# A change to a kernel

A Trainium2 kernel in raw Bass. Each change is traced through the code before it is run; then its result is given, and at the end why.

## The inputs

The reference program's inputs, by name, type and shape:

~~~text
x: float32 [3125, 32]
src: int32 [100000]
dst: int32 [100000]
edge_attr_4: float32 [100000, 4]
L0_gnn_W1: float32 [64, 64]
L0_gnn_b1: float32 [64]
L0_gnn_W2: float32 [64, 128]
L0_gnn_b2: float32 [128]
L0_gnn_W3: float32 [128, 64]
L0_gnn_b3: float32 [64]
L0_gnn_W4: float32 [64, 32]
L0_gnn_b4: float32 [32]
L2_gnn_weight: float32 [32, 32]
L2_gnn_bias: float32 [32]
L3_gnn_Wl1: float32 [32, 256]
L3_gnn_Wr1: float32 [32, 256]
L3_gnn_att1: float32 [8, 32]
L3_gnn_b1: float32 [32]
L3_gnn_g1: float32 [32]
L3_gnn_be1: float32 [32]
L3_gnn_Wl2: float32 [32, 256]
L3_gnn_Wr2: float32 [32, 256]
L3_gnn_att2: float32 [8, 32]
L3_gnn_b2: float32 [32]
L3_gnn_g2: float32 [32]
L3_gnn_be2: float32 [32]
L3_gnn_Wl3: float32 [32, 256]
L3_gnn_Wr3: float32 [32, 256]
L3_gnn_att3: float32 [8, 32]
L3_gnn_b3: float32 [32]
L3_gnn_g3: float32 [32]
L3_gnn_be3: float32 [32]
~~~

## The kernel

This version passes the check below. Parts that the changes do not touch are left out, as marked.

~~~python
from contextlib import ExitStack
import numpy as np
import concourse.bass as bass
from concourse import mybir
ALU = mybir.AluOpType
ACT = mybir.ActivationFunctionType
AX = mybir.AxisListType
F32 = mybir.dt.float32
BF16 = mybir.dt.bfloat16
I32 = mybir.dt.int32
P = 128
N = 3125
C = 32
E = 100000
W = -(-N // P)
LAST = N - (W - 1) * P
BLOCK = 256
BLOCKS = -(-E // BLOCK)
STEPS = -(-(BLOCKS + W - 1) // 8) * 8
SLOTS = 2 * STEPS
G = SLOTS // 8
HALF = G // 2
ROWS = 4
NO_NODE = 8191
HID = 64
H = 8
HC = H * C
LAYERS = 3
JB = 16
SG = SLOTS // JB
BIG = 1e30
EPS = 1e-5
TAB = C + 3 * C // 2
ZC = HC + H
DVE_SLOTS = 5
NT = -(-(W * P) // 512)
YT = -(-2 * W // 4)
assert G % 2 == 0 and SLOTS % JB == 0 and SG % 4 == 0
def build(nc, x, edge_blocks, L0, W_gcn, b_gcn, gat, out):
    with ExitStack() as ctx:
        def sb(name, shape, dt=F32):
            return ctx.enter_context(nc.sbuf_tensor(name, shape, dt))
        def sem(name):
            return ctx.enter_context(nc.semaphore(name))
        ps = ctx.enter_context(nc.psum_tensor("ps", [P, 8, 512], F32))
        table = nc.dram_tensor("table", [W * P, TAB], F32).ap()
        turned_dram = nc.dram_tensor("turned_dram", [G, P, 8 * P], BF16).ap()
        xs_dram = nc.dram_tensor("xs_dram", [G, P, 8 * C], F32).ap()
        X = sb("X", [P, W, C])
# ... lines 50 to 180 left out
        turned_kept, xs_kept, xs_copied = sem("turned_kept"), sem("xs_kept"), sem("xs_copied")
        lin_copied, prod_made, prod_summed = sem("lin_copied"), sem("prod_made"), sem("prod_summed")
        x_turned = sem("x_turned")
        xT_copied = sem("xT_copied")
# ... lines 185 to 207 left out
        def pipelined(eng, both, front, back):
            front(0, 0)
            with eng.Fori(0, HALF - 1) as i:
                both((i, 1), (i, 0))
                both((i + 1, 0), (i, 1))
            both((HALF - 1, 1), (HALF - 1, 0))
            back(HALF - 1, 1)
# ... lines 215 to 235 left out
        def weigh(eng, b, lo, hi):
            return eng.tensor_tensor(
                px[b][:, lo:hi, 0:HC].rearrange("p j (h c) -> p j h c", h=H),
                px[b][:, lo:hi, HC:HC + H].unsqueeze(3).broadcast_to([P, hi - lo, H, C]),
                xs[:, b, lo:hi, :].unsqueeze(2).broadcast_to([P, hi - lo, H, C]), ALU.mult)
        def pool_weighs(pool, l):
            def group(i, b):
                g = l * G + 2 * i + b
                pool.wait_ge(p_made, 2 * g + 2)
                pool.wait_ge(xs_in[b], 16 * (l * HALF + i + 1))
                weigh(pool, b, DVE_SLOTS, 8).then_inc(px_made_pool, 1)
            with pool.Fori(0, HALF) as i:
                group(i, 0)
                group(i, 1)
# ... lines 250 to 270 left out
        def window_of(eng, code, k):
            return nc.s_assert_within(eng.snap((code >> (5 * k)) & 31), 0, W - 1,
                                      skip_runtime_bounds_check_because="DVE clamps the windows that it packs")
        def load_windows(sp, which, i, b):
            done = which * G + 2 * i + b
            sp.wait_ge(xd_summed, done + 1)
            code = sp.value_load(packed[0:1, bass.ds(2 * i + b, 1)], min_val=0, max_val=(1 << 20) - 1)
            for k in range(4):
                w = window_of(sp, code, k)
                sp.dma_start(xwin[:, b, k, :], table[bass.ds(w * P, P), C:TAB].bitcast(BF16)
                             ).then_inc(xwin_in[b], 16)
        def sp_pass0(sp):
            sp.wait_ge(table_stored, 16)
            def group(i, b):
                load_windows(sp, 0, i, b)
                sp.wait_ge(turned_made, 2 * i + b + 1)
                sp.dma_start(turned_dram[bass.ds(2 * i + b, 1), :, :].rearrange("a p c -> (a p) c"),
                             turned[:, b, :]).then_inc(turned_stored[b], 16)
                sp.wait_ge(turned_stored[b], 16 * (i + 1))
                sp.sem_inc(turned_kept, 1)
# ... lines 291 to 297 left out
            def group(i, b):
                load_windows(sp, l + 1, i, b)
                sp.dma_start(turned[:, b, :], turned_dram[bass.ds(2 * i + b, 1), :, :].rearrange("a p c -> (a p) c")
                             ).then_inc(turned_in[b], 16)
                sp.wait_ge(xs_copied, l * G + 2 * i + b + 3)
                sp.dma_start(xs_dram[bass.ds(2 * i + b, 1), :, :].rearrange("a p c -> (a p) c"),
                             xs[:, b, :, :].rearrange("p j c -> p (j c)")).then_inc(xs_stored[b], 16)
                sp.wait_ge(xs_stored[b], 16 * (l * HALF + i + 1))
                sp.sem_inc(xs_kept, 1)
# ... lines 307 to 309 left out
        def sp_sum_side(sp, l):
            sp.wait_ge(x_turned, (l + 2) * G + 2)
            def group(i, b):
                sp.wait_ge(px_made, l * G + 2 * i + b + 1)
                sp.wait_ge(px_made_pool, l * G + 2 * i + b + 1)
                sp.dma_start(xs[:, b, :, :].rearrange("p j c -> p (j c)"),
                             xs_dram[bass.ds(2 * i + b, 1), :, :].rearrange("a p c -> (a p) c")
                             ).then_inc(xs_in[b], 16)
            with sp.Fori(0, HALF) as i:
                group(i, 0)
                group(i, 1)
        def store_table(sp, n):
            sp.wait_ge(table_ready, n + 1)
            sp.dma_start(table.rearrange("(w p) c -> p w c", p=P), tab[:, :, :]).then_inc(table_stored, 16)
# ... lines 324 to 365 left out
            def front(i, b):
                g = 2 * i + b
                act.wait_ge(hot_turned, g + 1)
                act.wait_ge(turned_kept, g + 1)
                act.activation(turned[:, b, :], ps[:, 0:2, :].rearrange("p k c -> p (k c)"), ACT.Copy
                               ).then_inc(turned_made, 1)
            def front2(i, b):
                act.wait_ge(x_turned, 2 * i + b + 3)
                act.activation(xT[:, b, :], ps[:, 3, :], ACT.Copy).then_inc(xT_copied, 1)
            def back(i, b):
                g = 2 * i + b
                act.wait_ge(h1_summed, g + 1)
                act.activation(h1, ps[:, 4, :], ACT.Relu, bias=bcol[:, 0:1]).then_inc(h1_made, 1)
            def back2(i, b):
                g = 2 * i + b
                act.wait_ge(h2_summed, g + 1)
                act.activation(h2, ps[:, 5:7, :].rearrange("p k c -> p (k c)"), ACT.Relu, bias=bcol[:, 1:2]
                               ).then_inc(h2_made, 1)
            def both(f, k):
                front(*f)
                back(*k)
                back2(*k)
                front2(*f)
            pipelined(act, both, lambda i, b: (front(i, b), front2(i, b)), lambda i, b: (back(i, b), back2(i, b)))
        def pair(b, k):
            n = 2 + 2 * ((4 * b + k) % 3)
            return ps[:, n:n + 2, :]
        def act_gather_side(act, l):
            base = (l + 1) * G
            def front(i, b):
                g = 2 * i + b
                act.wait_ge(gathered[b], 128 * ((3 + l) * HALF + i + 1))
                act.wait_ge(xs_kept, l * G + g + 1)
                act.activation(xs[:, b, :, :], rows[:, b, :, 0:C], ACT.Copy).then_inc(xs_copied, 1)
                act.wait_ge(x_turned, base + g + 3)
                act.activation(xT[:, b, :], ps[:, b, :], ACT.Copy).then_inc(xT_copied, 1)
            def back(i, b):
                for k in range(4):
                    act.wait_ge(z_summed, l * 4 * G + 8 * i + 4 * b + k + 1)
                    act.activation(lin[:, b, 2 * k:2 * k + 2, :], pair(b, k)[:, :, HC:ZC], ACT.Copy
                                   ).then_inc(lin_copied, 1)
            def both(f, k):
                back(*k)
                front(*f)
            pipelined(act, both, front, back)
        def act_sum_side(act, l):
            act.wait_ge(back_copied, (l + 1) * SG // 4)
            def group(i, b):
                act.wait_ge(agg_summed, (3 + l) * G + 2 * i + b - 1)
                sl = bass.ds(16 * i + 8 * b, 8)
                act.activation(px[b][:, :, HC:HC + H], logit[:, sl, :], ACT.Exp).then_inc(p_made, 1)
                act.activation(px[b][:, :, HC + H:HC + 2 * H], endmax[:, sl, :], ACT.Copy).then_inc(p_made, 1)
            with act.Fori(0, HALF) as i:
                group(i, 0)
                group(i, 1)
        def act_small(act, n, rows_):
            act.wait_ge(small_turned, n + 1)
            for k in range(NT):
                c = min(512, W * P - 512 * k)
                act.activation(nodeT[0:rows_, 512 * k:512 * k + c], ps[0:rows_, k, 0:c], ACT.Copy
                               ).then_inc(small_copied, 1)
        def act_root(act, n):
            act.wait_ge(root_asked, n + 1)
            act.activation(root[:, 0:powers[n].shape[1]], powers[n], ACT.Sqrt).then_inc(root_done, 1)
        @block.scalar
        def _(act):
            for dst, srcw in weights:
                act.dma_start(dst, srcw).then_inc(weights_in, 16)
            for n in range(2 * SG // 4):
                act.wait_ge(flags_turned, n + 1)
                tile = (newF, newR)[n // (SG // 4)]
                k = n % (SG // 4)
                act.activation(tile[:, 4 * k:4 * k + 4, :].rearrange("p g e -> p (g e)"), ps[:, n % 8, :], ACT.Copy
                               ).then_inc(flags_copied, 1)
            act_pass0(act)
            act_small(act, 0, HID)
            for n in range(4):
                act_root(act, n)
            act_small(act, 1, C)
            act_root(act, 4)
            for l in range(LAYERS):
                act_small(act, 2 + l, C)
                act_gather_side(act, l)
                act.wait_ge(logit_made, (l + 1) * G)
                view = logit[:, :, :].rearrange("p (j g) h -> p g j h", j=JB)
                def stage_order(n):
                    for k in range(4):
                        ins = act.activation(staged[:, n % 2, k * P:(k + 1) * P].rearrange("p (j h) -> p j h", h=H),
                                             view[:, 4 * n + k, :, :], ACT.Copy)
                    ins.then_inc(order_staged, 1)
                stage_order(0)
                stage_order(1)
                for n in range(SG // 4):
                    act.wait_ge(order_turned, l * (SG // 4) + n + 1)
                    if n + 2 < SG // 4:
                        stage_order(n + 2)
                    act.activation(order1[:, 4 * n:4 * n + 4, :].rearrange("p g e -> p (g e)"), ps[:, n % 4, :],
                                   ACT.Copy).then_inc(order_copied, 1)
                act_sum_side(act, l)
                act.wait_ge(exp_asked, l + 1)
                act.activation(selfcol[:, 0:2, :, :], selfcol[:, 0:2, :, :], ACT.Exp).then_inc(exp_done, 1)
                for n in range(YT):
                    c = min(4, 2 * W - 4 * n) * P
                    act.wait_ge(y_turned, l * YT + n + 1)
                    act.activation(yT[:, 512 * n:512 * n + c], ps[:, 1 + n % 6, 0:c], ACT.Copy).then_inc(y_copied, 1)
                act_root(act, 5 + l)
            act_root(act, 5 + LAYERS)
        def pe_dst_rows(pe, b, bank):
            for j in range(8):
                q = 64 * (j % 2) + C
                for s in range(3):
                    mm = pe.matmul(ps[q:q + C, bank, (j // 2) * P:(j // 2 + 1) * P],
                                   xwin[:, b, j // 2, s * C:(s + 1) * C], turned[:, b, j * P:(j + 1) * P],
                                   start=(s == 0), stop=(s == 2))
            mm.then_inc(xd_summed, 1)
        def pe_src_rows(pe, b, bank):
            for j in range(8):
                q = 64 * (j % 2)
                for s in range(3):
                    mm = pe.matmul(ps[q:q + C, bank, (j // 2) * P:(j // 2 + 1) * P],
                                   rowparts[b][:, j, 2 * C + s * C:2 * C + (s + 1) * C], identb[:, :],
                                   start=(s == 0), stop=(s == 2))
            mm.then_inc(x_turned, 1)
        def pe_pass0(pe):
            def front_a(i, b):
                pe.wait_ge(hot_made, 2 * i + b + 1)
                for j in range(8):
                    mm = pe.transpose(ps[:, j // 4, (j % 4) * P:(j % 4 + 1) * P], hot[:, b, j, :], ident[:, :])
                mm.then_inc(hot_turned, 1)
            def front_b(i, b):
                pe.wait_ge(turned_made, 2 * i + b + 1)
                pe.wait_ge(xwin_in[b], 64 * (i + 1))
                pe_dst_rows(pe, b, 3)
            def front_c(i, b):
                pe.wait_ge(gathered[b], 128 * (i + 1))
                pe_src_rows(pe, b, 3)
            def back_a(i, b):
                g = 2 * i + b
                pe.wait_ge(xT_copied, g + 1)
                pe.sem_inc(begun_pe, 1)
                for q in range(2):
                    mm = pe.matmul(ps[64 * q:64 * q + 64, 4, :], w1[64 * q:64 * q + 64, :], xT[64 * q:64 * q + 64, b, :],
                                   start=True, stop=True)
                mm.then_inc(h1_summed, 1)
            def back_b(i, b):
                pe.wait_ge(h1_made, 2 * i + b + 1)
                for q in range(2):
                    mm = pe.matmul(ps[:, 5 + q, :], w2[64 * q:64 * q + 64, :], h1[64 * q:64 * q + 64, :],
                                   start=True, stop=True)
                mm.then_inc(h2_summed, 1)
            def back_c(i, b):
                pe.wait_ge(h2_made, 2 * i + b + 1)
                for j in range(8):
                    at = (j % 2) * 512 + (j // 2) * P
                    mm = pe.matmul(ps[:, 7, j * HID:(j + 1) * HID], h2[:, at:at + P], w3[:, :], start=True, stop=True)
                mm.then_inc(h3_summed, 1)
            def back_d(i, b):
                pe.wait_ge(h3_made, 2 * i + b + 1)
                pe.wait_ge(acc_added, 8 * i + 4 * b + 1)
                for j in range(8):
                    k = j // 2
                    mm = pe.matmul(ps[:, 2, k * (HID + 1):(k + 1) * (HID + 1)], hot[:, b, j, :], h3[:, j, :],
                                   start=(j % 2 == 0), stop=(j % 2 == 1))
                mm.then_inc(agg_summed, 1)
            def both(f, k):
                front_a(*f)
                back_a(*k)
                front_b(*f)
                back_b(*k)
                front_c(*f)
                back_c(*k)
                back_d(*k)
            pipelined(pe, both, lambda i, b: (front_a(i, b), front_b(i, b), front_c(i, b)),
                      lambda i, b: (back_a(i, b), back_b(i, b), back_c(i, b), back_d(i, b)))
        def pe_gcn(pe, pas):
            base = pas * G
            def group(i, b):
                g = base + 2 * i + b
                if pas == 1:
                    pe.wait_ge(srchot_made, 4 * i + 2 * b + 2)
                    for j in range(8):
                        pe.matmul(ps[:, 7, 0:W], srchot[:, b, j, 0:P], srchot[:, b, j, P:P + W],
                                  start=False, stop=False, skip_group_check=True)
                pe.wait_ge(hot_made, g + 1)
                pe.wait_ge(gathered[b], 128 * (pas * HALF + i + 1))
                pe.wait_ge(acc_added, 4 * g - 3)
                for j in range(8):
                    k = j // 2
                    mm = pe.matmul(ps[:, b, k * 3 * C:(k + 1) * 3 * C], hotb[:, b, j, :],
                                   rowparts[b][:, j, 2 * C:5 * C],
                                   start=(j % 2 == 0), stop=(j % 2 == 1))
                mm.then_inc(agg_summed, 1)
            if pas == 1:
                pe.wait_ge(zeros_made, 1)
                pe.wait_ge(srchot_made, 2)
                pe.matmul(ps[:, 7, 0:W], zeros[:, 0:P], zeros[:, 0:W], start=True, stop=False, skip_group_check=True)
            with pe.Fori(0, HALF) as i:
                group(i, 0)
                group(i, 1)
            if pas == 1:
                pe.matmul(ps[:, 7, 0:W], zeros[:, 0:P], zeros[:, 0:W], start=False, stop=True,
                          skip_group_check=True).then_inc(degree_summed, 1)
        def pe_gather_side(pe, l):
            base = (l + 1) * G
            def front_a(i, b):
                pe.wait_ge(turned_in[b], 16 * (l * HALF + i + 1))
                pe.wait_ge(xwin_in[b], 64 * ((l + 1) * HALF + i + 1))
                pe_dst_rows(pe, b, b)
            def front_b(i, b):
                pe.wait_ge(gathered[b], 128 * ((3 + l) * HALF + i + 1))
                pe_src_rows(pe, b, b)
            def back(i, b):
                pe.wait_ge(xT_copied, base + 2 * i + b + 1)
                for k in range(4):
                    n = l * 4 * G + 8 * i + 4 * b + k
                    pe.wait_ge(prod_made, n + 1)
                    for q in range(2):
                        mm = pe.matmul(pair(b, k)[:, q, 0:ZC], xT[64 * q:64 * q + 64, b, k * P:(k + 1) * P],
                                       wcat[l][64 * q:64 * q + 64, :], start=True, stop=True)
                    mm.then_inc(z_summed, 1)
            def both(f, k):
                front_a(*f)
                back(*k)
                front_b(*f)
            pe.wait_ge(zn_read, (l + 1) * W)
            pipelined(pe, both, lambda i, b: (front_a(i, b), front_b(i, b)), back)
        def pe_order(pe, l):
            for n in range(SG // 4):
                if n >= 4:
                    pe.wait_ge(order_copied, l * (SG // 4) + n - 3)
                pe.wait_ge(order_staged, l * (SG // 4) + n + 1)
                for k in range(4):
                    mm = pe.transpose(ps[:, n % 4, k * P:(k + 1) * P], staged[:, n % 2, k * P:(k + 1) * P], ident[:, :])
                mm.then_inc(order_turned, 1)
            for k in range(2):
                pe.wait_ge(carry_asked, 4 * l + 2 * k + 1 + 2)
                pe.transpose(ps[0:1, 4, 0:P], carrycol[:, 2 * k:2 * k + 1], ident[:, :]).then_inc(carry_turned, 1)
                pe.wait_ge(carry_asked, 4 * l + 2 * k + 2 + 2)
                pe.transpose(ps[:, 5, 0:1], carry[0:1, 2 * k + 1, :], ident[0:1, 0:1]).then_inc(carry_turned, 1)
            pe.wait_ge(back_asked, l + 1)
            for n in range(SG // 4):
                if n >= 4:
                    pe.wait_ge(back_copied, l * (SG // 4) + n - 3)
                for k in range(4):
                    mm = pe.transpose(ps[:, n % 4, k * P:(k + 1) * P], order1[:, 4 * n + k, :], ident[:, :])
                mm.then_inc(back_turned, 1)
        def pe_sum_side(pe, l):
            def group(i, b):
                g = l * G + 2 * i + b
                pe.wait_ge(hot_made, 3 * G + g + 1)
                pe.wait_ge(px_made, g + 3)
                pe.wait_ge(px_made_pool, g + 3)
                pe.wait_ge(acc_added, 12 * G + 4 * g - 3)
                for j in range(8):
                    mm = pe.matmul(ps[:, 4 * b + j // 2, 0:HC + 2 * H], hot[:, b, j, :], px[b][:, j, :],
                                   start=(j % 2 == 0), stop=(j % 2 == 1))
                mm.then_inc(agg_summed, 1)
            with pe.Fori(0, HALF) as i:
                group(i, 0)
                group(i, 1)
        def pe_small(pe, n, src_, cols, weight):
            pe.wait_ge(small_asked, n + 1)
            for w in range(W):
                mm = pe.transpose(ps[0:cols, w // 4, (w % 4) * P:(w % 4 + 1) * P], src_[:, w, 0:cols], ident[:, :])
            mm.then_inc(small_turned, 1)
            pe.wait_ge(small_copied, NT * (n + 1))
            if weight is not None:
                for w in range(W):
                    mm = pe.matmul(out_at(w), nodeT[0:cols, w * P:(w + 1) * P], weight, start=True, stop=True)
                mm.then_inc(small_summed, 1)
        def out_at(w):
            return ps[:, 7, w * C:(w + 1) * C] if w < 16 else ps[:, 0, (w - 16) * C:(w - 15) * C]
        def pe_self_sums(pe, l):
            for w in range(W):
                if w >= 8:
                    pe.wait_ge(zn_read, l * W + w - 7)
                pe.matmul(ps[:, w % 8, 0:ZC], nodeT[0:C, w * P:(w + 1) * P], wsum[l][:, :],
                          start=True, stop=True).then_inc(zn_summed, 1)
        def pe_attention_out(pe, l):
            pe.wait_ge(y_asked, l + 1)
            for n in range(YT):
                if n >= 6:
                    pe.wait_ge(y_copied, l * YT + n - 5)
                for k in range(4 * n, min(4 * n + 4, 2 * W)):
                    w, t = k // 2, k % 2
                    mm = pe.transpose(ps[:, 1 + n % 6, (k % 4) * P:(k % 4 + 1) * P], ysum[:, w, t * P:(t + 1) * P],
                                      ident[:, :])
                mm.then_inc(y_turned, 1)
            pe.wait_ge(y_copied, (l + 1) * YT)
            for w in range(W):
                for t in range(2):
                    mm = pe.matmul(out_at(w), yT[:, (2 * w + t) * P:(2 * w + t + 1) * P], wstk[l][:, t, :],
                                   start=(t == 0), stop=(t == 1))
            mm.then_inc(y_summed, 1)
            for s in range(2):
                pe.wait_ge(bn_asked, 2 * l + s + 1)
                for w in range(W):
                    mm = pe.matmul(ps[:, 1 + s, 0:C], ones[:, :], rest[:, w, :], start=(w == 0), stop=(w == W - 1))
                mm.then_inc(bn_summed, 1)
        @block.tensor
        def _(pe):
            pe.sem_inc(xd_summed, 2)
            pe.sem_inc(x_turned, 2)
            pe.sem_inc(turned_kept, 2)
            pe.sem_inc(xs_kept, 2)
            pe.sem_inc(xs_copied, 2)
            pe.sem_inc(prod_made, 2)
            pe.sem_inc(acc_added, 1)
            pe.wait_ge(consts_made, 6)
            pe.wait_ge(counts_made, 1)
            pe.matmul(ps[:, 0, 0:W - 1], ones[:, :], win[:, 0, 1:W], start=True, stop=True).then_inc(counts_summed, 1)
            pe.wait_ge(blocks_floated, 1)
            for g in range(4):
                for rp in range(2):
                    for k in range(4):
                        r, hf = 2 * rp + k // 2, k % 2
                        at = r * BLOCK + hf * P
                        mm = pe.transpose(ps[:, 2 * g + rp, k * P:(k + 1) * P], blocks_f[:, g, at:at + P], ident[:, :])
                    mm.then_inc(slots_turned, 1)
            pe.wait_ge(flags_spread, 1)
            for n in range(2 * SG // 4):
                spread = spreads[n // (SG // 4)].rearrange("p g j h -> p g (j h)")
                if n >= 8:
                    pe.wait_ge(flags_copied, n - 7)
                for k in range(4):
                    mm = pe.transpose(ps[:, n % 8, k * P:(k + 1) * P], spread[:, 4 * (n % (SG // 4)) + k, :], ident[:, :])
                mm.then_inc(flags_turned, 1)
            pe.wait_ge(flags_copied, 2 * SG // 4)
            for k in range(2):
                pe.wait_ge(carry_asked, 1)
                pe.transpose(ps[0:1, k, 0:P], anyreset[:, k:k + 1], ident[:, :]).then_inc(carry_turned, 1)
            pe.wait_ge(carry_asked, 2)
            pe.wait_ge(weights_made, 1)
            pe_pass0(pe)
            pe_small(pe, 0, acc, HID, w4[:, :])
            pe_gcn(pe, 1)
            pe_gcn(pe, 2)
            pe_small(pe, 1, T1, C, wg[:, :])
            for l in range(LAYERS):
                pe_small(pe, 2 + l, X, C, None)
                pe_self_sums(pe, l)
                pe_gather_side(pe, l)
                pe_order(pe, l)
                pe_sum_side(pe, l)
                pe_attention_out(pe, l)
        def wide(ap, cols):
            return ap.unsqueeze(2).broadcast_to([ap.shape[0], ap.shape[1], cols])
        def down(ap, k):
            return ap.unsqueeze(1).broadcast_to([ap.shape[0], k, ap.shape[1]])
        @block.vector
        def _(v):
            chain = [0]
            def link(ins):
                chain[0] += 1
                ins.then_inc(linked, 1)
                v.wait_ge(linked, chain[0])
            def tt(o, a, b, op):
                link(v.tensor_tensor(o, a, b, op))
            def ts(o, a, s1, s2, op0, op1=ALU.bypass):
                link(v.tensor_scalar(o, a, s1, s2, op0, op1))
            def stt(o, a, s_, b, op0, op1):
                link(v.scalar_tensor_tensor(o, a, s_, b, op0, op1))
            def cp(o, a):
                link(v.tensor_copy(o, a))
            asked = [0]
            def rsqrt():
                x_ = powers[asked[0]]
                asked[0] += 1
                v.sem_inc(root_asked, 1)
                v.wait_ge(root_done, asked[0])
                r_, t_ = root[:, 0:x_.shape[1]], root[:, C:C + x_.shape[1]]
                link(v.reciprocal(r_, r_))
                tt(t_, x_, r_, ALU.mult)
                tt(t_, t_, r_, ALU.mult)
                ts(t_, t_, -0.5, 1.5, ALU.mult, ALU.add)
                tt(x_, r_, t_, ALU.mult)
            def layernorm(of):
                mean, var = nodecol[:, 1, :], nodecol[:, 2, :]
                link(v.tensor_reduce(mean, of, AX.X, ALU.add))
                ts(mean, mean, 1.0 / C, None, ALU.mult)
                tt(T2[:, :, :], of, wide(mean, C), ALU.subtract)
                tt(rest[:, :, :], T2[:, :, :], T2[:, :, :], ALU.mult)
                link(v.tensor_reduce(var, rest[:, :, :], AX.X, ALU.add))
                ts(var, var, 1.0 / C, EPS, ALU.mult, ALU.add)
                rsqrt()
                tt(X[:, :, :], T2[:, :, :], wide(var, C), ALU.mult)
            def give_table(of):
                hi, mid, lo = (tabparts[:, :, (2 + k) * C:(3 + k) * C] for k in range(3))
                cp(tab[:, :, 0:C], of)
                cp(hi, of)
                tt(T2[:, :, :], of, hi, ALU.subtract)
                cp(mid, T2[:, :, :])
                tt(T2[:, :, :], T2[:, :, :], mid, ALU.subtract)
                cp(lo, T2[:, :, :])
                v.sem_inc(table_ready, 1)
            def out_parts():
                return [(slice(0, 16), ps[:, 7, :].rearrange("p (w c) -> p w c", c=C)),
                        (slice(16, W), ps[:, 0, 0:(W - 16) * C].rearrange("p (w c) -> p w c", c=C))]
            def make_hot(i, b, to):
                v.tensor_tensor(to[:, b, :, :], wide(dloc[:, bass.ds(16 * i + 8 * b, 8)], P),
                                down(iota[:, :], 8), ALU.is_equal).then_inc(hot_made, 1)
            def stage(pas, i, b):
                v.wait_ge(gathered[b], 128 * (pas * HALF + i + 1))
                v.tensor_copy(idx[:, b, :], src[:, bass.ds(16 * i + 8 * b + 16, 8)]).then_inc(idx_ready, 1)
            def add_steps(pas, i, b, banks, cols):
                g = pas * G + 2 * i + b
                v.wait_ge(agg_summed, g + 1)
                code = v.value_load(packed[0:1, bass.ds(2 * i + b, 1)], min_val=0, max_val=(1 << 20) - 1)
                for k in range(4):
                    w = window_of(v, code, k)
                    at = acc[:, bass.ds(w, 1), 0:cols].rearrange("p a c -> p (a c)")
                    v.wait_ge(acc_added, 4 * g + k + 1)
                    v.tensor_tensor(at, at, banks[k], ALU.add).then_inc(acc_added, 1)
            v.sem_inc(px_made_pool, 2)
            v.sem_inc(px_made, 2)
            v.memset(dst_i[:, (BLOCKS // P) * BLOCK:], NO_NODE).then_inc(x_zeroed, 1)
            v.memset(X[:, W - 1, :], 0.0).then_inc(x_zeroed, 1)
            v.memset(zeros[:, :], 0.0).then_inc(zeros_made, 1)
            v.wait_ge(edges_in, 32)
            v.wait_ge(x_zeroed, 2)
            cp(dst_all, dst_i)
            for w in range(1, W):
                link(v.tensor_scalar(junk, dst_all, float(P * w), 0.0, ALU.is_lt, ALU.add, accum_out=win[:, 0, w:w + 1]))
            v.sem_inc(counts_made, 1)
            before, blk0, blk1, steps, some = (win[:, k, :] for k in range(1, 6))
            ends, starts, shift, incr = (win[:, k, :] for k in range(6, 10))
            link(v.memset(before[:, 0:1], 0.0))
            link(v.memset(before[:, W:W + 1], float(E)))
            v.wait_ge(counts_summed, 1)
            cp(before[:, 1:W], ps[:, 0, 0:W - 1])
            cp(win_i[:, 0, :], before)
            ts(win_i[:, 0, :], win_i[:, 0, :], 8, None, ALU.arith_shift_right)
            cp(blk0, win_i[:, 0, :])
            ts(win_i[:, 1, :], before, float(BLOCK - 1), None, ALU.add)
            ts(win_i[:, 1, :], win_i[:, 1, :], 8, None, ALU.arith_shift_right)
            cp(blk1, win_i[:, 1, :])
            tt(steps[:, 0:W], blk1[:, 1:W + 1], blk0[:, 0:W], ALU.subtract)
            tt(some[:, 0:W], before[:, 1:W + 1], before[:, 0:W], ALU.is_gt)
            tt(steps[:, 0:W], steps[:, 0:W], some[:, 0:W], ALU.mult)
            v.wait_ge(consts_made, 6)
            link(v.tensor_tensor_scan(ends[:, 0:W], ones[:, 0:W], steps[:, 0:W], 0.0, ALU.mult, ALU.add))
            link(v.memset(starts[:, 0:1], 0.0))
            cp(starts[:, 1:W + 1], ends[:, 0:W])
            tt(shift, blk0, starts, ALU.subtract)
            tt(incr[:, 0:W], shift[:, 1:W + 1], shift[:, 0:W], ALU.subtract)
            link(v.memset(step_win, 0.0))
            cp(step_blk, step_no)
            for w in range(W):
                ts(step_tmp, step_no, ends[:, w:w + 1], None, ALU.is_ge)
                tt(step_win, step_win, step_tmp, ALU.add)
                stt(step_blk, step_tmp, incr[:, w:w + 1], step_blk, ALU.mult, ALU.add)
            ts(step_blk, step_blk, float(BLOCKS - 1), 0.0, ALU.min, ALU.max)
            cp(block_no[:, :], step_blk[:, STEPS:STEPS + 4])
            v.sem_inc(steps_made, 1)
            ts(step_tmp, step_win, float(W - 1), None, ALU.min)
            quad = step_tmp[0:1, 0:STEPS].rearrange("p (g k) -> p g k", k=4)
            code = win[0:1, :, :].rearrange("p a b -> p (a b)")[:, 0:G]
# ... lines 823 to 847 left out
            def in_order(ap):
                return ap.rearrange("p (j g) -> p g j", j=JB).unsqueeze(3).broadcast_to([P, SG, JB, H])
# ... lines 850 to 871 left out
            cp(identb[:, :], ident[:, :])
            v.sem_inc(weights_made, 1)
            v.wait_ge(x_in, 32)
            give_table(X[:, :, :])
            v.wait_ge(flags_copied, 2 * SG // 4)
            for k, f in enumerate((newF, newR)):
                link(v.tensor_reduce(anyreset[:, k:k + 1], f[:, :, :], AX.XY, ALU.min))
            v.sem_inc(carry_asked, 1)
            v.wait_ge(carry_turned, 2)
            for k in range(2):
                cp(resetrow[0:1, k, :], ps[0:1, k, 0:P])
            v.sem_inc(carry_asked, 1)
            v.wait_ge(table_stored, 16)
            link(v.memset(acc[:, :, 0:HID + 1], 0.0))
            link(v.memset(h3[:, :, HID:HID + 1], 1.0))
            for b in range(2):
                v.tensor_copy(idx[:, b, :], src[:, 8 * b:8 * b + 8]).then_inc(idx_ready, 1)
            def front0(i, b):
                make_hot(i, b, hot)
                stage(0, i, b)
            def back0(i, b):
                g = 2 * i + b
                v.wait_ge(h3_summed, g + 1)
                v.tensor_tensor(h3[:, :, 0:HID], ps[:, 7, :].rearrange("p (j c) -> p j c", j=8),
                                down(b3row[:, :], 8), ALU.add).then_inc(h3_biased, 1)
                v.wait_ge(h3_biased, g + 1)
                v.tensor_scalar(h3[:, :, 0:HID], h3[:, :, 0:HID], 0.0, None, ALU.max).then_inc(h3_made, 1)
                add_steps(0, i, b, [ps[:, 2, k * (HID + 1):(k + 1) * (HID + 1)] for k in range(4)], HID + 1)
            pipelined(v, lambda f, k: (front0(*f), back0(*k)), front0, back0)
            v.wait_ge(acc_added, 4 * G + 1)
            v.sem_inc(small_asked, 1)
            count, most, inv, rs, dis, out_rs = (nodecol[:, k, :] for k in (0, 1, 3, 4, 5, 7))
            cp(count, acc[:, :, HID])
            ts(most, count, 1.0, None, ALU.max)
            link(v.reciprocal(inv, most))
            cp(rs, most)
            ts(empty[:, :], count, 0.0, -BIG, ALU.is_equal, ALU.mult)
            v.wait_ge(small_summed, 1)
            tt(T1[:, :, :], wide(count, C), down(b4row[:, :], W), ALU.mult)
            for w, o in out_parts():
                tt(T1[:, w, :], T1[:, w, :], o, ALU.add)
            tt(T1[:, :, :], T1[:, :, :], wide(inv, C), ALU.mult)
            tt(T1[:, :, :], T1[:, :, :], X[:, :, :], ALU.add)
            layernorm(T1[:, :, :])
            rsqrt()
            ts(dis, count, 0.0, None, ALU.is_gt)
            tt(dis, dis, rs, ALU.mult)
            def gcn(pas):
                def front(i, b):
                    if pas == 1:
                        sl = bass.ds(16 * i + 8 * b, 8)
                        v.tensor_tensor(srchot[:, b, :, 0:P], wide(src_b[:, sl], P), down(iota[:, :], 8), ALU.is_equal
                                        ).then_inc(srchot_made, 1)
                        v.tensor_tensor(srchot[:, b, :, P:P + W], wide(src_a[:, sl], W), down(iota[:, 0:W], 8),
                                        ALU.is_equal).then_inc(srchot_made, 1)
                    make_hot(i, b, hotb)
                    stage(pas, i, b)
                def back(i, b):
                    add_steps(pas, i, b, [ps[:, b, k * 3 * C:(k + 1) * 3 * C] for k in range(4)], 3 * C)
                link(v.memset(acc[:, :, 0:3 * C], 0.0))
                v.wait_ge(table_stored, 16 * (pas + 1))
                pipelined(v, lambda f, k: (front(*f), back(*k)), front, back)
                v.wait_ge(acc_added, 4 * G * (pas + 1) + 1)
                tt(T1[:, :, :], acc[:, :, 0:C], acc[:, :, C:2 * C], ALU.add)
                tt(acc[:, :, 0:C], T1[:, :, :], acc[:, :, 2 * C:3 * C], ALU.add)
            tt(T1[:, :, :], X[:, :, :], wide(dis, C), ALU.mult)
            give_table(T1[:, :, :])
            gcn(1)
            tt(T1[:, :, :], acc[:, :, 0:C], wide(dis, C), ALU.mult)
            tt(T1[:, :, :], T1[:, :, :], X[:, :, :], ALU.add)
            layernorm(T1[:, :, :])
            v.wait_ge(degree_summed, 1)
            ts(out_rs, ps[:, 7, 0:W], 1.0, None, ALU.max)
            rsqrt()
            tt(T1[:, :, :], X[:, :, :], wide(out_rs, C), ALU.mult)
            give_table(T1[:, :, :])
            gcn(2)
            tt(T1[:, :, :], acc[:, :, 0:C], wide(rs, C), ALU.mult)
            v.sem_inc(small_asked, 1)
            v.wait_ge(small_summed, 2)
            for w, o in out_parts():
                tt(T2[:, w, :], o, down(bgrow[:, :], w.stop - w.start), ALU.add)
            stt(T1[:, :, :], T2[:, :, :], 0.0, X[:, :, :], ALU.max, ALU.add)
            layernorm(T1[:, :, :])
            cp(X0[:, :, :], X[:, :, :])
            stretch = [(JB - 1) * H + h for h in range(H)]
            def scans(l):
                begin = newF[:, :, :].rearrange("p a b -> p (a b)")
                end = newR[:, :, :].rearrange("p a b -> p (a b)")
                L = SG * P
                def carries(k, column, resets):
                    cp(carrycol[:, 2 * k:2 * k + 1], column)
                    v.sem_inc(carry_asked, 1)
                    v.wait_ge(carry_turned, 2 + 4 * l + 2 * k + 1)
                    cp(carry[0:1, 2 * k, :], ps[0:1, 4, 0:P])
                    link(v.memset(carry[0:1, 2 * k + 1, :], -BIG))
                    got = carry[0:1, 2 * k, :].rearrange("p (j h) -> p h j", h=H)
                    res = resets.rearrange("p (j h) -> p h j", h=H)
                    to = carry[0:1, 2 * k + 1, :].rearrange("p (j h) -> p h j", h=H)
                    for h in range(H):
                        if k == 0:
                            o, a, c = to[:, h, 1:JB], res[:, h, 0:JB - 1], got[:, h, 0:JB - 1]
                        else:
                            o, a, c = to[:, h, JB - 2::-1], res[:, h, JB - 1:0:-1], got[:, h, JB - 1:0:-1]
                        link(v.tensor_tensor_scan(o, a, c, -BIG, ALU.add, ALU.max))
                    v.sem_inc(carry_asked, 1)
                    v.wait_ge(carry_turned, 2 + 4 * l + 2 * k + 2)
                    cp(carrycol[:, 2 * k + 1:2 * k + 2], ps[:, 5, 0:1])
                    return carrycol[:, 2 * k + 1:2 * k + 2]
                v.wait_ge(order_copied, (l + 1) * (SG // 4))
                link(v.tensor_tensor_scan(o2, begin, o1, -BIG, ALU.add, ALU.max))
                c = carries(0, o2[:, L - 1:L], resetrow[0:1, 0, :])
                link(v.tensor_tensor_scan(o2, begin, o1, c, ALU.add, ALU.max))
                link(v.tensor_tensor_scan(o1[:, ::-1], end[:, ::-1], o2[:, ::-1], -BIG, ALU.add, ALU.max))
                c = carries(1, o1[:, 0:1], resetrow[0:1, 1, :])
                link(v.tensor_tensor_scan(o1[:, ::-1], end[:, ::-1], o2[:, ::-1], c, ALU.add, ALU.max))
                v.sem_inc(back_asked, 1)
                for n in range(SG // 4):
                    v.wait_ge(back_turned, l * (SG // 4) + n + 1)
                    m = ps[:, n % 4, :].rearrange("p (g j h) -> p g j h", g=4, j=JB)
                    for k in range(4):
                        lg = logit[:, 4 * n + k::SG, :]
                        tt(lg, lg, m[:, k, :, :], ALU.subtract)
                        ins = v.tensor_tensor(endmax[:, 4 * n + k::SG, :], m[:, k, :, :],
                                              wide(last[:, 4 * n + k::SG], H), ALU.mult)
                        if k == 3:
                            ins.then_inc(back_copied, 1)
                        else:
                            link(ins)
            for l in range(LAYERS):
                give_table(X[:, :, :])
                v.sem_inc(small_asked, 1)
                for w in range(W):
                    v.wait_ge(zn_summed, l * W + w + 1)
                    stt(prodself[:, w, :], ps[:, w % 8, 0:HC], 0.0, attrow[l][:, :], ALU.max, ALU.mult)
                    v.tensor_copy(lself[:, w, :], ps[:, w % 8, HC:ZC]).then_inc(zn_read, 1)
                selfsum = selfcol[:, 0, :, :]
                v.wait_ge(table_stored, 16 * (l + 4))
                link(v.tensor_reduce(selfsum.rearrange("p w h -> p (w h)"),
                                     prodself.rearrange("p w (h c) -> p (w h) c", h=H), AX.X, ALU.add))
                v.wait_ge(zn_read, (l + 1) * W)
                tt(lself[:, :, :], lself[:, :, :], selfsum, ALU.add)
                def front(i, b):
                    stage(3 + l, i, b)
                def back(i, b):
                    g = l * G + 2 * i + b
                    for k in range(4):
                        v.wait_ge(lin_copied, 4 * g + k + 1)
                        v.scalar_tensor_tensor(prod[b][:, 2 * k:2 * k + 2, :], pair(b, k)[:, :, 0:HC], 0.0,
                                               down(attrow[l][:, :], 2), ALU.max, ALU.mult).then_inc(prod_made, 1)
                    v.wait_ge(prod_made, 4 * g + 6)
                    sums = zsum[:, b, :]
                    v.tensor_reduce(sums, prod[b].rearrange("p j (h c) -> p (j h) c", h=H), AX.X, ALU.add
                                    ).then_inc(prod_summed, 1)
                    v.wait_ge(prod_summed, 2 * g + 1)
                    v.tensor_tensor(sums, sums, lin[:, b, :, :].rearrange("p j h -> p (j h)"), ALU.add
                                    ).then_inc(prod_summed, 1)
                    v.wait_ge(prod_summed, 2 * g + 2)
                    sl = bass.ds(16 * i + 8 * b, 8)
                    v.tensor_tensor(logit[:, sl, :], sums.rearrange("p (j h) -> p j h", h=H), wide(gone[:, sl], H),
                                    ALU.add).then_inc(logit_made, 1)
                pipelined(v, lambda f, k: (front(*f), back(*k)), front, back)
                link(v.memset(acc[:, :, :], 0.0))
                scans(l)
                def front(i, b):
                    g = l * G + 2 * i + b
                    make_hot(i, b, hot)
                    v.wait_ge(p_made, 2 * g + 2)
                    v.wait_ge(xs_in[b], 16 * (l * HALF + i + 1))
                    weigh(v, b, 0, DVE_SLOTS).then_inc(px_made, 1)
                def back(i, b):
                    add_steps(3 + l, i, b, [ps[:, 4 * b + k, 0:HC + 2 * H] for k in range(4)], HC + 2 * H)
                pipelined(v, lambda f, k: (front(*f), back(*k)), front, back)
                v.wait_ge(acc_added, 4 * G * (4 + l) + 1)
                a, s0, s1, m = (selfcol[:, k, :, :] for k in (2, 0, 1, 3))
                tt(a, acc[:, :, HC + H:HC + 2 * H], wide(empty[:, :], H), ALU.add)
                tt(m, a, lself[:, :, :], ALU.max)
                tt(s0, a, m, ALU.subtract)
                tt(s1, lself[:, :, :], m, ALU.subtract)
                v.sem_inc(exp_asked, 1)
                v.wait_ge(exp_done, l + 1)
                tt(a, acc[:, :, HC:HC + H], s0, ALU.mult)
                tt(a, a, s1, ALU.add)
                link(v.reciprocal(m, a))
                stt(s0, m, 1.0 / H, s0, ALU.mult, ALU.mult)
                stt(s1, m, 1.0 / H, s1, ALU.mult, ALU.mult)
                y4 = ysum.rearrange("p w (h c) -> p w h c", h=H)
                z4 = yself.rearrange("p w (h c) -> p w h c", h=H)
                tt(y4, acc[:, :, 0:HC].rearrange("p w (h c) -> p w h c", h=H),
                   s0.unsqueeze(3).broadcast_to([P, W, H, C]), ALU.mult)
                tt(z4, X[:, :, :].unsqueeze(2).broadcast_to([P, W, H, C]),
                   s1.unsqueeze(3).broadcast_to([P, W, H, C]), ALU.mult)
                tt(ysum, ysum, yself, ALU.add)
                v.sem_inc(y_asked, 1)
                v.wait_ge(y_summed, l + 1)
                for w, o in out_parts():
                    tt(T1[:, w, :], o, down(brow[l][:, 0, :], w.stop - w.start), ALU.add)
                if l < LAYERS - 1:
                    stt(T1[:, :, :], T1[:, :, :], 0.01, T1[:, :, :], ALU.mult, ALU.max)
                tt(T1[:, :, :], T1[:, :, :], X[:, :, :], ALU.add)
                ts(T1[:, W - 1, :], T1[:, W - 1, :], lastmask[:, 0:1], None, ALU.mult)
                cp(rest[:, :, :], T1[:, :, :])
                v.sem_inc(bn_asked, 1)
                v.wait_ge(bn_summed, 2 * l + 1)
                ts(bn[:, 0, :], ps[:, 1, 0:C], 1.0 / N, None, ALU.mult)
                tt(T2[:, :, :], T1[:, :, :], down(bn[:, 0, :], W), ALU.subtract)
                ts(T2[:, W - 1, :], T2[:, W - 1, :], lastmask[:, 0:1], None, ALU.mult)
                tt(rest[:, :, :], T2[:, :, :], T2[:, :, :], ALU.mult)
                v.sem_inc(bn_asked, 1)
                v.wait_ge(bn_summed, 2 * l + 2)
                ts(bn[:, 1, :], ps[:, 2, 0:C], 1.0 / N, EPS, ALU.mult, ALU.add)
                rsqrt()
                tt(bn[:, 2, :], bn[:, 1, :], brow[l][:, 1, :], ALU.mult)
                tt(T2[:, :, :], T2[:, :, :], down(bn[:, 2, :], W), ALU.mult)
                tt(X[:, :, :], T2[:, :, :], down(brow[l][:, 2, :], W), ALU.add)
            tt(T1[:, :, :], X[:, :, :], X0[:, :, :], ALU.add)
            layernorm(T1[:, :, :])
            v.sem_inc(table_ready, 1)
def kernel(**inputs):
    import numpy as _np
    import concourse.bacc as _bacc
    from concourse import mybir as _mybir
    from concourse.bass_utils import run_bass_kernel_spmd as _run
    nc = _bacc.Bacc("TRN2", target_bir_lowering=False, num_devices=1)
    arrays = {}
    def given(name, a):
        a = _np.ascontiguousarray(a)
        arrays[f"in_{name}"] = a
        return nc.dram_tensor(f"in_{name}", a.shape, _mybir.dt.from_np(a.dtype), kind="ExternalInput").ap()
    src, dst = _np.asarray(inputs["src"]), _np.asarray(inputs["dst"])
    pad = BLOCKS * BLOCK - E
    none = _np.full(pad + 1, NO_NODE, dst.dtype)
    rows = [_np.concatenate([src, _np.zeros(pad, src.dtype)]), _np.concatenate([dst, none[1:]]),
            _np.concatenate([none[:1], dst, none[1:]])[:-1], _np.concatenate([dst[1:], none])]
    blocks = _np.stack([r.reshape(BLOCKS, BLOCK) for r in rows], axis=1).reshape(BLOCKS, ROWS * BLOCK)
    x = given("x", inputs["x"])
    edge_blocks = given("edge_blocks", blocks)
    L0 = [given(f"L0_{k}", inputs[f"L0_gnn_{k}"]) for k in ("W1", "b1", "W2", "b2", "W3", "b3", "W4", "b4")]
    W_gcn, b_gcn = given("W_gcn", inputs["L2_gnn_weight"]), given("b_gcn", inputs["L2_gnn_bias"])
    gat = [[given(f"{k}{l}", inputs[f"L3_gnn_{k}{l}"]) for k in ("Wl", "Wr", "att", "b", "g", "be")]
           for l in range(1, LAYERS + 1)]
    out = nc.dram_tensor("out_0", (N, C), _mybir.dt.from_np(_np.dtype("float32")), kind="ExternalOutput").ap()
    build(nc, x, edge_blocks, L0, W_gcn, b_gcn, gat, out)
    r = _run(nc, [arrays], core_ids=[0])
    return r.results[0]["out_0"]
~~~

## The check

Each version is built for the chip and then run in the instruction-level simulator with its race detector on. The run must end, and the outputs must be finite and agree with the reference within bounds. A version can fail by a data race, a semaphore race, a deadlock, NaN or inf, wrong values, a read of memory that it has not written, or a refusal by the build. The simulator fills memory that was never written with NaN and refuses most reads of bytes that still belong to an earlier tile.

## Change 1, to the kernel above

~~~diff
--- before.py
+++ after.py
@@ -578,7 +578,7 @@
                 pe.wait_ge(xT_copied, base + 2 * i + b + 1)
                 for k in range(4):
                     n = l * 4 * G + 8 * i + 4 * b + k
-                    pe.wait_ge(prod_made, n + 1)
+                    pe.wait_ge(prod_made, n + 1 + (b == 0 and k < 2))
                     for q in range(2):
                         mm = pe.matmul(pair(b, k)[:, q, 0:ZC], xT[64 * q:64 * q + 64, b, k * P:(k + 1) * P],
                                        wcat[l][64 * q:64 * q + 64, :], start=True, stop=True)
@@ -669,7 +669,7 @@
             pe.sem_inc(turned_kept, 2)
             pe.sem_inc(xs_kept, 2)
             pe.sem_inc(xs_copied, 2)
-            pe.sem_inc(prod_made, 2)
+            pe.sem_inc(prod_made, 3)
             pe.sem_inc(acc_added, 1)
             pe.wait_ge(consts_made, 6)
             pe.wait_ge(counts_made, 1)
@@ -1019,7 +1019,7 @@
                         v.wait_ge(lin_copied, 4 * g + k + 1)
                         v.scalar_tensor_tensor(prod[b][:, 2 * k:2 * k + 2, :], pair(b, k)[:, :, 0:HC], 0.0,
                                                down(attrow[l][:, :], 2), ALU.max, ALU.mult).then_inc(prod_made, 1)
-                    v.wait_ge(prod_made, 4 * g + 6)
+                    v.wait_ge(prod_made, 4 * g + 7)
                     sums = zsum[:, b, :]
                     v.tensor_reduce(sums, prod[b].rearrange("p j (h c) -> p (j h) c", h=H), AX.X, ALU.add
                                     ).then_inc(prod_summed, 1)
~~~

### Trace

1. The diff by hunk.
 - `pe_gather_side.back`: the wait on `prod_made` becomes `n + 1 + (b == 0 and k < 2)`. It guards PE's write to `pair(b, k)`, PSUM banks 2 to 7.
 - PE prologue: the `prod_made` credit goes from 2 to 3.
 - Vector `back`: the wait before `tensor_reduce` of `prod[b]` goes from `4 * g + 6` to `4 * g + 7`.

2. Bank map. From `n = 2 + 2 * ((4 * b + k) % 3)`, the pairs for b=0, k=0..3 are (2,3), (4,5), (6,7), (2,3). For b=1 they are (4,5), (6,7), (2,3), (4,5). Call them 0,1,2,0,1,2,0,1; the next i begins again with 0,1,2,0. The distance back to the previous use is 2 for b=0,k=0 (position 6 to 8), 2 for b=0,k=1 (7 to 9), 5 for b=0,k=2, and 3 for all others.

3. What each wait now proves. With a credit of 3, value n+1 means n-2 products are done, numbers 0 to n-3. Value n+2 means n-1 products, numbers 0 to n-2. Distance 3 needs product n-3 and distance 2 needs n-2. The extra 1 falls on exactly b=0 with k=0 and k=1, the two places of distance 2.

4. First trip, l=0, i=0, b=0: the waits are 2, 3, 3, 4 for n=0..3. The credit of 3 passes the first three, which use three different pairs. n=3 returns to banks 2,3 and needs one product, that of n=0. For b=1, n=4..7 wait for 5..8: n=4 into (4,5) needs product 1, n=7 needs product 4, also (4,5).

5. Middle, i=1, b=0: n=8 waits for 10, so 7 products, through n=6, the last user of (2,3). n=9 waits for 11, through product 7, the last user of (4,5). n=10 waits for 11 and writes (6,7), last used by n=5. Last trip, G=104: n=415 waits for 416, so products through 412, and position 412%8=4 used (4,5) as position 7 does. The next layer starts at n=416 and its wait of 418 needs products through 414. All earlier products precede it anyway, by `zn_read` and the layer order.

6. Can ScalarE still be reading a bank that PE overwrites? `back` on ScalarE copies `pair(b, k)[:, :, HC:ZC]`. Vector executes `v.wait_ge(lin_copied, 4 * g + k + 1)` before the product, so a finished product implies a finished lin copy. Both readers are covered. Pairs n-1 and n-2, perhaps still being read, differ from pair n wherever the shorter wait applies. The Trainium skill's PSUM page makes any overlap of two engines on one bank and quadrant an error, and none remains here.

7. Does the deeper lead let ScalarE overwrite `lin[:, b]` early? The write for g, k=0 waits on `z_summed` of n=4g. The last reader is Vector's add for g-2. Vector waits `prod_summed` for that add before its logit operation and before product 4g-4. For b=1, PE now proves products through 4g-3, for b=0 through 4g-2. Both include 4g-4, so the add is complete, with one product to spare at b=1.

8. Is `xT[:, b]` disturbed? ScalarE writes it after `x_turned` for its own g, which PE signals in `front_b` after `back` of g-1. The skill's TensorE page has matmuls completing in program order, so the reads by g-2 are over. Banks 0 and 1 are gated by `xT_copied`, which the diff leaves alone.

9. Vector's wait. Before the reduction of g there are 3 + 4g + 4 = 4g + 7 increments in all, so the wait is exactly all four products of this g. g=0 gives 7 and the last g of layer 0, 103, gives 419. A stale 4g+6 would have passed early; it was raised with the credit.

10. Could the waits deadlock? PE's real threshold is n-2 or n-1 where it was n-1, never stricter. Vector's is the same set. Could two increments meet a wait ambiguously? PE's credit precedes its own matmuls, and Vector's first product follows `lin_copied`, hence those matmuls. Later increments come from Vector alone.

11. Expression: `b` and `k` are Python integers, so the added term is a bool, 0 or 1, added to the loop expression. `act_gather_side` is printed where it matters. Left-out parts of `pool_gathers` and `sp_gather_side` cannot be checked for `prod_made`.

12. Weighing: no fault found. The riskiest access is PE's write for b=0, k=0 and k=1, two uses after the last, closed by `(b == 0 and k < 2)`. `lin` at b=1 has one product to spare. The forecast is a pass.

Verdict before the run: it passes the check (chance of passing: 95 in 100).

### Result

The version passed the check.

## Why change 1 passed

A near version failed with a data race:

~~~text
PsumBankConflict: PSUM bank conflict (core 0): PE WRITE(ps) and the earlier DVE READ(ps) both use PSUM bank 2, partitions 0-31, and nothing orders them: the earlier instruction is DVE instruction #2662 and engine PE is only synchronized with DVE instructions through #2661.
[cut]
~~~

From that version to this one:

~~~diff
--- before.py
+++ after.py
@@ -579,5 +579,5 @@
                 for k in range(4):
                     n = l * 4 * G + 8 * i + 4 * b + k
-                    pe.wait_ge(prod_made, n + 1)
+                    pe.wait_ge(prod_made, n + 1 + (b == 0 and k < 2))
                     for q in range(2):
                         mm = pe.matmul(pair(b, k)[:, q, 0:ZC], xT[64 * q:64 * q + 64, b, k * P:(k + 1) * P],
~~~

PE may write `pair(b, k)` only after the last product that read those banks is done. Positions 4b+k = 0 to 7 use pairs 0,1,2,0,1,2,0,1, so b=0 with k=0 and k=1 return to a pair after only two steps; the others after three or five. With `pe.sem_inc(prod_made, 3)`, `n + 1` proves n-2 products, numbers 0 to n-3. That suffices for a distance of three, not of two. `n + 1 + (b == 0 and k < 2)` raises the proof to product n-2 at exactly those two places: n=8 waits for 10, seven products, through n=6, the last user of (2,3).

The near version lacks only that term. There n=8 waits for 9, six products, through n=5, one short. Its message has PE writing bank 2 against a DVE read, synchronized through #2661 where #2662 is needed: one instruction short, in a bank of pair (2,3). The message does not print n, so n=8 is likely.

The ScalarE lin copy is covered too, since Vector executes `v.wait_ge(lin_copied, 4 * g + k + 1)` before each product. Vector's `4 * g + 7` counts 3 + 4g + 4 increments, all four products of its g. The rule that two engines may not meet on one bank and quadrant is on the PSUM page of the Trainium skill; the message applies it to bank 2.

On a chip. No chip run of this version is shown, and a pass in the simulator leaves that open.

The trace in hindsight. The forecast was right. Steps 2 and 3 decided it: the distances of two at b=0, k=0 and k=1, matched to the extra 1 in the wait. Recounted: G=104; n=415 waits for 416, products through 412, and 412%8=4 shares (4,5) with position 7; n=9 waits for 11, eight products, through n=7; `lin` at b=1 has products through 4g-3 proved against 4g-4 needed, one to spare.

Step 11 left the unprinted parts of `pool_gathers` and `sp_gather_side` open; the pass shows no fault from them in that run. No second fault was named. The near run bears out step 12's choice of riskiest access.

To carry over. When a credit on a semaphore that guards a ring of PSUM bank pairs is raised, list the reuse distance at every position, the wrap to the next trip included, and check that each wait still proves the last reader of that pair.
